# A change to a kernel

A Trainium2 kernel in raw Bass. Each change is traced through the code before it is run; then its result is given, and at the end why.

## The inputs

From the reference program:

~~~python
kernel_name = 'mk_cond_seq_d2_seqx_r8_4e81e3'
~~~

The reference program's inputs, by name, type and shape:

~~~text
x: float32 [2, 512, 144]
cond_1152: float32 [2, 144]
L0_cond_w_adaln: float32 [144, 864]
L0_cond_b_adaln: float32 [864]
L0_cond_w_qkv: float32 [144, 432]
L0_cond_b_qkv: float32 [432]
L0_cond_w_proj: float32 [144, 144]
L0_cond_b_proj: float32 [144]
L0_cond_w_gate: float32 [144, 4]
L0_cond_w1: float32 [4, 144, 576]
L0_cond_b1: float32 [4, 576]
L0_cond_w2: float32 [4, 576, 144]
L0_cond_b2: float32 [4, 144]
L1_cond_w_qkv: float32 [144, 432]
L1_cond_b_qkv: float32 [432]
L1_cond_w_proj: float32 [144, 144]
L1_cond_b_proj: float32 [144]
L1_cond_w_fc1: float32 [144, 576]
L1_cond_b_fc1: float32 [576]
L1_cond_w_fc2: float32 [576, 144]
L1_cond_b_fc2: float32 [144]
L1_cond_w_ada: float32 [144, 864]
L1_cond_b_ada: float32 [864]
~~~

## The kernel

This version passes the check below. Parts that the changes do not touch are left out, as marked.

~~~python
from contextlib import ExitStack
import concourse.bass as bass
from concourse import mybir
F32 = mybir.dt.float32
BF16 = mybir.dt.bfloat16
I32 = mybir.dt.int32
ALU = mybir.AluOpType
ACT = mybir.ActivationFunctionType
AX = mybir.AxisListType
P = 128
B, N, C = 2, 512, 144
NT = N // P
NH, HD = 16, 9
NP = NH // 2
CR = C - P
E, HID = 4, 4 * C
CH = E * HID // P
E2 = E // 2
CHH = CH // 2
CH1 = -(-HID // P)
L = 2
EPS = 1e-6
SCALE = HD ** -0.5
PARTS = 3
PAIRS = 6
PROWS = PAIRS * HD
MPARTS = 2
SROWS = PROWS + MPARTS
HALF = 64
QRUNS = ((0, 0, 3), (1, 3, 2), (2, 5, 1))
KRUNS = ((0, 3), (3, 2), (5, 1))
G = 4
HG = NH // G
OW = 32
LEAD = 14
STACK = {0: ((0, 2), (16, 1), (32, 0)), 1: ((49, 1), (65, 0)), 2: ((82, 0),)}
BIAS_ROWS = (48, 81, 98)
ROWS = 99
MASK1, MASK2 = 49, 82
WCOLS = {}
# ... lines 41 to 45 left out
WN = _at
UNITS = NP * NT
GU = 2 * NT
def attention(first, last, after, done=0):
    s = []
    total = UNITS * last + UNITS
    unit = [UNITS * first + done]
    def maximum():
        u = unit[0]
        if u >= total:
            return []
        unit[0] += 1
        out = [("max", u)]
        if u % GU == 0 and u > UNITS * first:
            out += [("msplit", u // GU - 1, 0)]
        if u % GU == 1 and u > UNITS * first + 1:
            out += [("msplit", u // GU - 1, 1), ("mturn", u // GU - 1)]
        if u == total - 1:
            out += [("msplit", u // GU, 0), ("msplit", u // GU, 1), ("mturn", u // GU)]
        return out
    while unit[0] < UNITS * first + LEAD:
        s += maximum()
    before = None
    for n in range(first, last + 1):
        for g in range(HG):
            for k in range(NT):
                s += [("slot", n, g, k, 0)] + maximum() + [("slot", n, g, k, 1)] + maximum()
                if before is not None:
                    s += [("sum",) + before]
                    if before[2] == NT - 1:
                        s += [("ocopy",) + before[:2]]
                    if before[2] == 0 and before[:2] != (first, 0):
                        prev = HG * before[0] + before[1] - 1
                        s += [("oturn", prev // HG, prev % HG)]
                before = (n, g, k)
                s += after.get((n, g, k), [])
    s += [("sum",) + before, ("ocopy",) + before[:2], ("oturn",) + before[:2]]
    return s
def qkv(l, b):
    return [("qk", l, b, c) for c in (2, 0, 1)] + [("v", l, b, k) for k in range(NT // 2)]
def moe(b, tail):
    s = [("fc1", b, 0, 0, CHH)]
    s += [("fc2", b, e, j) for e in range(E2) for j in range(2)]
    s += [("fc1", b, 1, 0, CHH)]
    s += [("fc2", b, E2 + e, j) for e in range(E2) for j in range(2)]
    return s + tail
def schedule():
    s = [("ada", 0, 0), ("ln", 0, 0, 0), ("ada", 0, 1), ("ada", 0, 2), ("turn", 0, 0, "qkv"), ("ln", 0, 1, 0)]
    s += qkv(0, 0) + [("turn", 0, 1, "qkv"), ("ada", 1, 0), ("ada", 1, 1)] + qkv(0, 1) + [("ada", 1, 2)]
    after = {(1, 0, 3): [("osplit", 0, 0)], (1, 1, 0): [("turn", 0, 0, "proj")],
             (1, 1, 2): [("proj", 0, 0), ("ln", 0, 0, 1)],
             (1, 3, 0): [("turn", 0, 0, "mlp")], (1, 3, 1): [("gate", 0)]}
    s += attention(0, 1, after)
    s += [("osplit", 0, 1), ("turn", 0, 1, "proj"), ("proj", 0, 1), ("ln", 0, 1, 1)]
    s += moe(0, [("addmoe", 0)])
    s += [("turn", 0, 1, "mlp"), ("gate", 1), ("ln", 1, 0, 0)]
    m1 = moe(1, [("addmoe", 1)])
    s += m1[:3] + [("turn", 1, 0, "qkv")] + m1[3:5] + qkv(1, 0) + m1[5:]
    s += [("ln", 1, 1, 0)]
    after = {(2, 0, 3): [("turn", 1, 1, "qkv")], (2, 1, 0): [("qk", 1, 1, 2)], (2, 1, 1): [("qk", 1, 1, 0)],
             (2, 1, 2): [("qk", 1, 1, 1)], (2, 1, 3): [("v", 1, 1, 0)], (2, 2, 0): [("v", 1, 1, 1)],
             (3, 0, 3): [("osplit", 1, 0)], (3, 1, 0): [("turn", 1, 0, "proj")],
             (3, 1, 2): [("proj", 1, 0), ("ln", 1, 0, 1)],
             (3, 3, 0): [("turn", 1, 0, "mlp")]}
    s += attention(2, 3, after)
    s += [("osplit", 1, 1), ("mlp1", 0, 0, 1), ("turn", 1, 1, "proj"), ("proj", 1, 1), ("ln", 1, 1, 1),
          ("mlp1", 0, 1, CH1), ("mlp2", 0, 0), ("mlp2", 0, 1), ("turn", 1, 1, "mlp"),
          ("mlp1", 1, 0, CH1), ("mlp2", 1, 0), ("mlp2", 1, 1)]
    return s
SCHED = schedule()
LATE0, LATE1 = 10, 6
PIECES = (((0, 2), (2, NP)), ((0, 4), (4, NP)), ((0, 2), (2, NP)), ((0, 4), (4, NP)))
LOADS = 8
def banks_used(stage):
    kind = stage[0]
# ... lines 121 to 124 left out
    if kind in ("qk", "v", "mturn"):
        return 0, 1
    if kind in ("fc1", "mlp1"):
        return 0, stage[-1] - stage[-2]
    if kind == "slot":
        return 0, 2
    if kind in ("max", "oturn", "proj", "gate", "fc2", "mlp2"):
        return 1, 0
    return 0, 0
S_AT, T_AT = [0], [0]
# ... lines 135 to 138 left out
WHERE = {_stage: _i for _i, _stage in enumerate(SCHED)}
assert len(WHERE) == len(SCHED)
def t_end(*stage):
    return T_AT[WHERE[stage] + 1]
def s_end(*stage):
    return S_AT[WHERE[stage] + 1]
def scores_ended(n):
    return t_end("slot", n, HG - 1, NT - 1, 1)
def hidden_parts(e):
    lo, parts = (e % E2) * HID, []
    while lo < (e % E2 + 1) * HID:
        hi = min((lo // P + 1) * P, (e % E2 + 1) * HID)
        parts.append((lo // P, lo % P, lo % P + hi - lo))
        lo = hi
    return parts
def hidden_made(i, c):
    for j in range(i - 1, -1, -1):
        if SCHED[j][0] in ("fc1", "mlp1") and SCHED[j][-2] <= c < SCHED[j][-1]:
            return T_AT[j] + c - SCHED[j][-2] + 1
def build(nc, t, out):
    ctx = ExitStack()
    with ctx:
        def sb(name, shape, dt=F32):
            return ctx.enter_context(nc.sbuf_tensor(name, shape, dt))
        def sem(name):
            return ctx.enter_context(nc.semaphore(name))
        S_BANKS = [ctx.enter_context(nc.psum_tensor(f"sbank{i}", [P, 2, 512], F32)) for i in range(2)]
        T_BANKS = [ctx.enter_context(nc.psum_tensor(f"tbank{i}", [P, 512], F32)) for i in range(3)]
        O_BANK = ctx.enter_context(nc.psum_tensor("obank", [P, 512], F32))
        NS, NTB = len(S_BANKS), len(T_BANKS)
        qk_dram = nc.dram_tensor("qk_parts", (B * L, 2, PROWS, NH, N), BF16, kind="Internal").ap()
        mod_dram = nc.dram_tensor("modulation", (L, 3, B, 2, C), F32, kind="Internal").ap()
        ident = sb("ident", [P, P])
# ... lines 172 to 175 left out
        before = sb("before", [P, E, E])
# ... lines 177 to 179 left out
        wproj = [sb(f"wproj{l}", [P, C]) for l in range(L)]
# ... lines 181 to 206 left out
        Qs = [sb(f"Qs{b}", [P, NP, N], BF16) for b in range(B)]
        Ks = [sb(f"Ks{b}", [P, NP, N], BF16) for b in range(B)]
        Va = [sb(f"Va{b}", [P, NT, NH, OW]) for b in range(B)]
        probs = sb("prob", [P, 2, G, N])
        oT = sb("oT", [P, 2, N])
        nmax = sb("nmax", [P, 2, 2, GU])
        mpart = sb("mpart", [P, 2, 2, MPARTS, GU], BF16)
        mT = sb("mT", [2 * MPARTS * GU, 2, P], BF16)
        rec = [sb(f"rec{i}", [P, NT, G]) for i in range(2)]
        big = sb("big", [P, CHH * N])
        hmid = big[:, :].rearrange("p (c n) -> p c n", n=N)
# ... lines 218 to 225 left out
        lg = sb("lg", [P, NT, E])
# ... lines 227 to 233 left out
        attn = sb("attn", [P, NT, C])
# ... lines 235 to 243 left out
        s_full, s_free = sem("s_full"), sem("s_free")
# ... lines 245 to 254 left out
        qk_split = sem("qk_split")
        qk_out = [sem(f"qk_out{n}") for n in range(B * L)]
        qk_in = [[sem(f"qk_in{n}_{i}") for i in range(len(PIECES[n]))] for n in range(B * L)]
        m_first = sem("m_first")
        m_split = sem("m_split")
        m_in = [sem(f"m_in{i}") for i in range(4)]
        p_used = sem("p_used")
        o_copied = sem("o_copied")
        x_ready = sem("x_ready")
# ... lines 264 to 270 left out
        def _(sp):
            def row(v):
                return v.rearrange("(a n) -> a n", a=1)
# ... lines 274 to 304 left out
            for i, stage in enumerate(SCHED):
# ... lines 306 to 339 left out
                if stage[0] == "slot" and stage[4] == 0 and late:
                    if not waited[0]:
                        sp.wait_ge(mod_out, 16 * (3 * L - 1))
                        waited[0] = True
                    done, place, source = late.pop(0)
                    sp.dma_start(place, source).then_inc(done, 16)
                if stage[0] == "mturn":
# ... lines 347 to 349 left out
                    for par in range(2):
                        r = HALF * par + PROWS
                        sp.dma_start(Qs[b][r:r + MPARTS, hp:hp + 2, :],
                                     mT[MPARTS * GU * par:MPARTS * GU * (par + 1), m % 2, :]).then_inc(m_in[m % 4], 16)
        @block.gpsimd
        def _(pool):
            G_ = nc.gpsimd
# ... lines 357 to 360 left out
            def load_raw(name):
                done = ld_raw[name != "qkv0"]
                w, bias = sources[name]
                a, n = WCOLS[name]
                for rows in STACK.values():
                    lo, k = rows[0][0], len(rows)
                    if name == "w1":
                        for e in range(E):
                            src = t[w][e, P:C, :].unsqueeze(0).to_broadcast([k, CR, HID])
                            pool.dma_start(wraw[lo:lo + k * CR, a + e * HID:a + (e + 1) * HID], src).then_inc(done, 16)
                    else:
                        src = t[w][P:C, :].unsqueeze(0).to_broadcast([k, CR, n])
                        pool.dma_start(wraw[lo:lo + k * CR, a:a + n], src).then_inc(done, 16)
                for r in BIAS_ROWS:
                    if bias is not None:
                        src = t[bias].rearrange("e h -> (e h)") if name == "w1" else t[bias]
                        pool.dma_start(wraw[r:r + 1, a:a + n], src.rearrange("(o n) -> o n", o=1)).then_inc(done, 16)
            step = [0]
            def link(ins):
                step[0] += 1
                ins.then_inc(pool_step, 1)
                pool.wait_ge(pool_step, step[0])
            def split_weights(a, n):
                raw, stk = wraw[:, a:a + n], wstk[:, a:a + n]
                link(G_.tensor_copy(stk, raw))
                link(G_.tensor_scalar(stk, stk, mask1[0:ROWS, 0:1], 0.0, ALU.mult, ALU.add))
                link(G_.tensor_tensor(raw, raw, stk, ALU.add))
                link(G_.tensor_copy(stk, raw))
                link(G_.tensor_scalar(stk, stk, mask2[0:ROWS, 0:1], 0.0, ALU.mult, ALU.add))
                return G_.tensor_tensor(stk, raw, stk, ALU.add)
# ... lines 391 to 403 left out
            G_.affine_select(out=before[:, :, :], in_=before[:, :, :], compare_op=ALU.is_gt, fill=0.0, base=0,
                             pattern=[[1, E], [-1, E]], channel_multiplier=0).then_inc(c_ready, 1)
            pool.wait_ge(c_ready, 1)
            pool.wait_ge(ld_raw[0], 16 * 6)
            split_weights(*WCOLS["qkv0"]).then_inc(w_split, 1)
            pool.wait_ge(w_split, 1)
            for name in sources:
                if name != "qkv0":
                    load_raw(name)
            pool.wait_ge(ld_raw[1], 16 * (5 * 3 + 3 * E + 5 * 3))
            pool.wait_ge(qk_split, 3)
            for name, last in (("proj0", "gate"), ("w1", "w1"), ("qkv1", "fc1")):
                a = WCOLS[name][0]
                split_weights(a, sum(WCOLS[last]) - a).then_inc(w_split, 1)
        @block.vector
        def _(dve):
            V = nc.vector
            step = [0]
            def signal(ins):
                step[0] += 1
                ins.then_inc(dve_step, 1)
                return step[0]
            def link(ins):
                dve.wait_ge(dve_step, signal(ins))
            def take(at):
                dve.wait_ge(s_full, at + 1)
                return S_BANKS[at % NS]
            turned = {b: [s for s in SCHED if s[0] == "turn" and s[2] == b] for b in range(B)}
            prepared = [0, 0]
            def natural_free(b):
                if prepared[b]:
                    dve.wait_ge(t_full, t_end(*turned[b][prepared[b] - 1]))
                prepared[b] += 1
# ... lines 437 to 455 left out
            def heads_innermost(l):
                a = WCOLS[f"qkv{l}"][0]
                for src, dst in ((wqkv[l][:, :], wqk[l][:, :]), (wstk[:, a:a + 3 * C], wqk_stk[l][:, :])):
                    for w in range(2):
                        heads = src[:, w * C:(w + 1) * C].rearrange("p (i a d) -> p d a i", a=2, d=HD)
                        for par in range(2):
                            to = dst[:, w * P:(w + 1) * P].rearrange("p (d a i) -> p d a i", a=2, i=NP)
                            V.tensor_copy(to[:, :, par], heads[:, 0:HD - 1, par])
                        lo = 2 * P + w * NH
                        ins = V.tensor_copy(dst[:, lo:lo + NH].rearrange("p (a i) -> p a i", a=2),
                                            heads[:, HD - 1])
                ins.then_inc(w_ready, 1)
# ... lines 468 to 480 left out
                def centre(tiles):
                    for k in tiles:
                        ins = V.scalar_tensor_tensor(hN[b][:, k, :], x[:, b, k, :], mv[:, b, k, 0:1],
                                                     mod[l][:, b, scale, :], ALU.subtract, ALU.mult)
                    return ins
# ... lines 486 to 524 left out
            def advance():
                while beside:
                    if next(beside[0], "ended") != "ended":
                        return
                    beside.pop(0)
            def finish():
                while beside:
                    advance()
            def gate_rows(l, b, gate):
                return mod[l][:, b, gate, :].unsqueeze(1).to_broadcast([P, NT, C])
            def split_chunk(c, copied):
                rows = (P, P, 2 * NH)[c]
                f, q = qkf[0:rows, c, :], qkp[0:rows, c, :, :]
                dve.wait_ge(t_free, copied)
                done = signal(V.tensor_tensor(f, f, q[:, 0, :], ALU.subtract))
                yield
                dve.wait_ge(dve_step, done)
                done = signal(V.tensor_copy(q[:, 1, :], f))
                yield
                dve.wait_ge(dve_step, done)
                V.tensor_tensor(q[:, 2, :], f, q[:, 1, :], ALU.subtract).then_inc(qk_split, 1)
# ... lines 546 to 558 left out
            def add_gated(l, b):
                done = signal(V.tensor_tensor(y[b][:, :, :], y[b][:, :, :], gate_rows(l, b, 5), ALU.mult))
                yield
                dve.wait_ge(dve_step, done)
                ins = V.tensor_tensor(x[:, b], x[:, b], y[b][:, :, :], ALU.add)
                if l:
                    ins.then_inc(x_ready, 1)
                    return
                done = signal(ins)
                yield
                dve.wait_ge(dve_step, done)
# ... lines 570 to 580 left out
            for i, stage in enumerate(SCHED):
# ... lines 582 to 620 left out
                elif kind == "proj":
                    _, l, b = stage
                    finish()
                    dve.wait_ge(mod_in[l][1], 16)
                    bank = take(s_at)
                    V.tensor_tensor(attn[:, :, :].rearrange("p (i t) c -> p i t c", i=2),
                                    bank[:, :, 0:2 * C].rearrange("p i (t c) -> p i t c", t=2),
                                    gate_rows(l, b, 2).rearrange("p (i t) c -> p i t c", i=2),
                                    ALU.mult).then_inc(s_free, 1)
                    dve.wait_ge(s_free, s_at + 1)
                    link(V.tensor_tensor(x[:, b], x[:, b], attn[:, :, :], ALU.add))
                elif kind == "gate":
                    b = stage[1]
                    bank = take(s_at)
                    V.tensor_copy(lg[:, :, :], bank[:, 0, 0:NT * E].rearrange("p (t e) -> p t e", e=E))\
                        .then_inc(s_free, 1)
                    dve.wait_ge(s_free, s_at + 1)
                    me = lg[:, :, :].unsqueeze(3).to_broadcast([P, NT, E, E])
                    other = lg[:, :, :].unsqueeze(2).to_broadcast([P, NT, E, E])
# ... lines 640 to 652 left out
                    V.tensor_tensor(cw[b][:, :, :], gex[:, :, :], gsum[:, :].unsqueeze(2).to_broadcast([P, NT, E]),
                                    ALU.mult).then_inc(cw_ready, 1)
                    beside.append(bias_of_experts(b))
                elif kind == "fc1":
# ... lines 657 to 661 left out
                elif kind == "fc2":
# ... lines 663 to 665 left out
                    elif j == 0:
                        dve.wait_ge(s_free, s_at)
                    bank = take(s_at)
                    for k in range(2):
                        ins = V.scalar_tensor_tensor(y[b][:, 2 * j + k, :], bank[:, k, 0:C],
                                                     cw[b][:, 2 * j + k, e:e + 1], y[b][:, 2 * j + k, :],
                                                     ALU.mult, ALU.add)
                    ins.then_inc(s_free, 1)
                    for _ in range(6):
                        advance()
                elif kind == "addmoe":
                    b = stage[1]
                    dve.wait_ge(s_free, s_at)
                    beside.append(add_gated(0, b))
                    finish()
                elif kind == "mlp2":
                    _, b, j = stage
                    tiles = slice(2 * j, 2 * j + 2)
                    bank = take(s_at)
                    V.tensor_tensor(y[b][:, tiles, :], bank[:, :, 0:C],
                                    bfc2[:, :].unsqueeze(1).to_broadcast([P, 2, C]), ALU.add).then_inc(s_free, 1)
                    dve.wait_ge(s_free, s_at + 1)
                    link(V.tensor_tensor(y[b][:, tiles, :], y[b][:, tiles, :], gate_rows(1, b, 5)[:, tiles, :], ALU.mult))
                    V.tensor_tensor(x[:, b, tiles, :], x[:, b, tiles, :], y[b][:, tiles, :], ALU.add)\
# ... lines 690 to 692 left out
                elif kind == "max":
                    u = stage[1]
                    m, j = u // GU, u % GU
                    if j == 0 and m >= 2:
                        dve.wait_ge(m_split, m - 1)
                    bank = take(s_at)
                    V.tensor_reduce(nmax[:, m % 2, :, j:j + 1], bank[:, :, :], AX.X, ALU.max,
                                    negate=True).then_inc(s_free, 1)
                    advance()
                elif kind == "msplit":
                    _, m, second = stage
                    if second:
                        dve.wait_ge(m_first, m + 1)
                        V.tensor_tensor(mpart[:, m % 2, :, 1, :], nmax[:, m % 2, :, :], mpart[:, m % 2, :, 0, :],
                                        ALU.subtract).then_inc(m_split, 1)
                    else:
                        if m >= 2:
                            dve.wait_ge(t_full, t_end("mturn", m - 2))
                        dve.wait_ge(s_free, s_end("max", GU * m + GU - 1))
                        V.tensor_copy(mpart[:, m % 2, :, 0, :], nmax[:, m % 2, :, :]).then_inc(m_first, 1)
                elif kind == "oturn":
                    _, n, g = stage
                    b = n % B
                    o = take(s_at)[:, 0, :].rearrange("p (t g w) -> p t g w", t=NT, g=G)
                    of = rec[g % 2][:, :, :]
                    link(V.reciprocal(of, o[:, :, :, HD]))
                    dst = oN[b][:, :, g * G * HD:(g + 1) * G * HD].rearrange("p t (g d) -> p t g d", d=HD)
                    V.tensor_tensor(dst, o[:, :, :, 0:HD], of.unsqueeze(3).to_broadcast([P, NT, G, HD]),
                                    ALU.mult).then_inc(s_free, 1)
                    if g == HG - 1:
                        dve.wait_ge(s_free, s_at + 1)
        @block.scalar
        def _(act):
            A = nc.scalar
            def take(at):
                act.wait_ge(t_full, at + 1)
                return T_BANKS[at % NTB]
            act.dma_start(cT[:, :], t["cond_1152"][:, 0:P].rearrange("b c -> c b"),
                          allow_slow_non_contiguous=True).then_inc(ld_c, 16)
            act.dma_start(cTr[:, :], t["cond_1152"][:, P:C].rearrange("b c -> c b"),
                          allow_slow_non_contiguous=True).then_inc(ld_c, 16)
            for i, stage in enumerate(SCHED):
                kind, t_at = stage[0], T_AT[i]
                if kind == "ada":
                    _, l, part = stage
                    if stage[1:] == (0, 0):
                        act.wait_ge(ld_c, 32)
                        A.activation(ex[:, :], cT[:, :], ACT.Exp, scale=-1.0).then_inc(silu_exp, 1)
                        A.activation(exr[:, :], cTr[:, :], ACT.Exp, scale=-1.0).then_inc(silu_exp, 1)
# ... lines 742 to 760 left out
                elif kind == "qk":
# ... lines 762 to 767 left out
                    A.activation(qkf[0:rows, c, :], bank[0:rows, :], ACT.Copy)
                    A.activation(qkp[0:rows, c, 0, :], bank[0:rows, :], ACT.Copy).then_inc(t_free, 1)
                elif kind == "v":
                    _, l, b, k = stage
                    n = B * l + b
                    if n < B:
                        act.wait_ge(v_ready[n], 1)
                    else:
                        act.wait_ge(p_used, NT * HG * (n - 1))
                    bank = take(t_at)
                    A.activation(Va[b][:, 2 * k:2 * k + 2, :, 0:HD],
                                 bank[:, 0:2 * C].rearrange("p (t h d) -> p t h d", t=2, d=HD),
                                 ACT.Copy).then_inc(t_free, 1)
                elif kind == "gate":
                    b = stage[1]
                    act.wait_ge(logit_ready, b + 1)
                    if b:
                        act.wait_ge(cw_ready, b)
                    A.activation(gex[:, :, :], lg[:, :, :], ACT.Exp).then_inc(gate_exp, 1)
                elif kind in ("fc1", "mlp1"):
                    lo, hi = stage[-2:]
                    prev = [j for j in range(i) if SCHED[j][0] in ("fc2", "mlp2")]
                    if prev and lo == 0:
                        act.wait_ge(s_full, S_AT[prev[-1] + 1])
                    if kind == "fc1" and stage[1:] == (0, 0, 0, CHH):
                        act.wait_ge(w_split, 4)
                    for c in range(lo, hi):
                        rows = P if kind == "fc1" else min(P, HID - c * P)
                        bank = take(t_at + c - lo)
                        A.activation(hmid[0:rows, c, :], bank[0:rows, :], ACT.Gelu_apprx_tanh).then_inc(t_free, 1)
                elif kind == "slot":
                    _, n, g, k, half = stage
                    done = NT * (HG * n + g) + k
                    if done >= 2 and half == 0:
                        act.wait_ge(p_used, done - 1)
                    for j in range(2):
                        bank = take(t_at + j)
                        A.activation(probs[:, k % 2, 2 * half + j, :], bank[:, :], ACT.Exp, scale=SCALE)\
                            .then_inc(t_free, 1)
                elif kind == "mturn":
                    m = stage[1]
                    if m >= 2:
                        act.wait_ge(m_in[(m - 2) % 4], 32 * ((m - 2) // 4 + 1))
                    bank = take(t_at)
                    A.activation(mT[:, m % 2, :], bank[0:2 * MPARTS * GU, 0:P // 2].bitcast(BF16), ACT.Copy)\
                        .then_inc(t_free, 1)
                elif kind == "ocopy":
                    _, n, g = stage
                    gn = HG * n + g
                    act.wait_ge(p_used, NT * (gn + 1))
                    if gn >= 2:
                        act.wait_ge(s_full, s_end("oturn", (gn - 2) // HG, (gn - 2) % HG))
                    A.activation(oT[:, gn % 2, :], O_BANK[:, :], ACT.Copy).then_inc(o_copied, 1)
            stores = [(s[1], s[2]) for s in SCHED if s[0] == "mlp2"]
            for at, (b, j) in enumerate(stores):
                tiles = slice(2 * j, 2 * j + 2)
                act.wait_ge(x_ready, at + 1)
                act.dma_start(out[b].rearrange("(t p) c -> p t c", p=P)[:, tiles, :],
                              x[:, b, tiles, :]).then_inc(stored, 16)
            act.wait_ge(stored, 16 * len(stores))
        @block.tensor
        def _(pe):
            M = nc.tensor
            turns = [0, 0]
            def fill_s(at):
                if at >= NS:
                    pe.wait_ge(s_free, at - NS + 1)
                return S_BANKS[at % NS]
            def fill_t(at):
                if at >= NTB:
                    pe.wait_ge(t_free, at - NTB + 1)
                return T_BANKS[at % NTB]
            def stacked(name, lo, hi):
                a, _ = WCOLS[name]
                return wstk[:, a + lo:a + hi]
            for i, stage in enumerate(SCHED):
# ... lines 844 to 873 left out
                elif kind == "qk":
# ... lines 875 to 882 left out
                    M.matmul(bank[0:cols, :], wqk_stk[l][:, lo:lo + cols], s[:, :],
                             start=False, stop=True).then_inc(t_full, 1)
                elif kind == "v":
                    _, l, b, k2 = stage
                    h, s = hT["a", b], hS["a", b]
                    pe.wait_ge(*((ld_qkv, 16) if l == 0 else (ld_w[1], 16 * LATE1)))
                    bank = fill_t(t_at)
                    for k in range(2):
# ... lines 891 to 896 left out
                elif kind == "proj":
                    _, l, b = stage
                    h, s = hT["a", b], hS["a", b]
                    pe.wait_ge(t_free, t_end("turn", l, b, "proj"))
                    pe.wait_ge(w_split, 2 if l == 0 else 4)
                    pe.wait_ge(ld_w[l], 16 * (LATE1 if l else LATE0))
                    bank = fill_s(s_at)
                    for k in range(NT):
                        at, to = slice(k * P, (k + 1) * P), bank[:, k // 2, k % 2 * C:(k % 2 + 1) * C]
                        M.matmul(to, h[:, at], wproj[l][:, :], start=True, stop=False)
                        ins = M.matmul(to, s[:, at], stacked(f"proj{l}", 0, C), start=False, stop=True)
                    ins.then_inc(s_full, 1)
                elif kind == "gate":
                    b = stage[1]
                    h, s = hT["b", b], hS["b", b]
                    pe.wait_ge(t_free, t_end("turn", 0, b, "mlp"))
                    bank = fill_s(s_at)
                    for k in range(NT):
                        at, to = slice(k * P, (k + 1) * P), bank[:, 0, k * E:(k + 1) * E]
                        M.matmul(to, h[:, at], wgate[:, :], start=True, stop=False)
                        ins = M.matmul(to, s[:, at], stacked("gate", 0, E), start=False, stop=True)
                    ins.then_inc(s_full, 1)
                elif kind in ("fc1", "mlp1"):
                    b = stage[1]
                    h, s = hT["b", b], hS["b", b]
                    name, w, base = ("w1", w1, CHH * stage[2]) if kind == "fc1" else ("fc1", wfc1, 0)
                    first, last = stage[-2:]
                    pe.wait_ge(w_split, 3 if kind == "fc1" else 4)
                    pe.wait_ge(t_free, t_end("turn", 0 if kind == "fc1" else 1, b, "mlp"))
                    for c in range(first, last):
                        rows = P if kind == "fc1" else min(P, HID - c * P)
# ... lines 928 to 932 left out
                elif kind in ("fc2", "mlp2"):
# ... lines 934 to 939 left out
                    for k in range(2):
                        at = slice((2 * j + k) * P, (2 * j + k + 1) * P)
                        for c, lo, hi in parts:
                            if k == 0:
                                pe.wait_ge(t_free, hidden_made(i, c))
                            if kind == "fc2":
                                chunk = CHH * (stage[2] // E2) + c
                                w = w2[lo:hi, chunk * C:(chunk + 1) * C]
                            else:
                                w = wfc2[lo:hi, c, :]
                            ins = M.matmul(bank[:, k, 0:C], hmid[lo:hi, c, at], w,
                                           start=(c == parts[0][0]), stop=(c == parts[-1][0]))
                    ins.then_inc(s_full, 1)
                elif kind == "max":
                    u = stage[1]
                    n, hp, k = u // UNITS, u % UNITS // NT, u % NT
                    b, at = n % B, slice(k * P, (k + 1) * P)
                    for piece, (lo, _) in enumerate(PIECES[n]):
                        if k == 0 and hp == lo:
                            pe.wait_ge(qk_in[n][piece], 16 * LOADS)
                    bank = fill_s(s_at)
                    for par in range(2):
                        rows = slice(HALF * par, HALF * par + PROWS)
                        ins = M.matmul(bank[:, par, :], Qs[b][rows, hp, at], Ks[b][rows, hp, :], start=True, stop=True)
                    ins.then_inc(s_full, 1)
                elif kind == "mturn":
                    m = stage[1]
                    pe.wait_ge(m_split, m + 1)
                    view = fill_t(t_at)[0:2 * MPARTS * GU, 0:P // 2].bitcast(BF16)
                    M.transpose(view, mpart[:, m % 2].rearrange("p a i u -> p (a i u)"), identb[:, :])\
                        .then_inc(t_full, 1)
                elif kind == "slot":
                    _, n, g, k, half = stage
                    b, hp, at = n % B, 2 * g + half, slice(k * P, (k + 1) * P)
                    if k == 0 and half == 0:
                        m = HG * n + g
                        pe.wait_ge(m_in[m % 4], 32 * (m // 4 + 1))
                    for par in range(2):
                        rows = slice(HALF * par, HALF * par + SROWS)
                        bank = fill_t(t_at + par)
                        M.matmul(bank[:, :], Ks[b][rows, hp, at], Qs[b][rows, hp, :],
                                 start=True, stop=True).then_inc(t_full, 1)
                elif kind == "sum":
                    _, n, g, k = stage
                    b, gn = n % B, HG * n + g
                    if k == 0 and gn:
                        pe.wait_ge(o_copied, gn)
                    pe.wait_ge(t_free, t_end("slot", n, g, k, 1))
                    for j in range(G):
                        ins = M.matmul(O_BANK[OW * j:OW * (j + 1), :], Va[b][:, k, G * g + j, :],
# ... lines 990 to 992 left out
                elif kind == "oturn":
                    _, n, g = stage
                    gn = HG * n + g
                    pe.wait_ge(o_copied, gn + 1)
                    bank = fill_s(s_at)
                    for q in range(NT):
                        ins = M.transpose(bank[:, 0, q * P:(q + 1) * P], oT[:, gn % 2, q * P:(q + 1) * P], ident[:, :])
                    ins.then_inc(s_full, 1)
def kernel(**inputs):
    import numpy as _np
    import concourse.bacc as _bacc
    from concourse import mybir as _mybir
    from concourse.bass_utils import run_bass_kernel_spmd as _run
    nc = _bacc.Bacc("TRN2", target_bir_lowering=False, num_devices=1)
    arrays, args = {}, {}
    for name, value in inputs.items():
        a = _np.ascontiguousarray(value)
        arrays[f"in_{name}_dram"] = a
        args[name] = nc.dram_tensor(f"in_{name}_dram", a.shape, _mybir.dt.from_np(a.dtype),
                                    kind="ExternalInput").ap()
    out = nc.dram_tensor("out_0_dram", (B, N, C), F32, kind="ExternalOutput").ap()
    build(nc, args, out)
    r = _run(nc, [arrays], core_ids=[0])
    return r.results[0]["out_0_dram"]
~~~

## The check

Each version is built for the chip and then run in the instruction-level simulator with its race detector on. The run must end, and the outputs must be finite and agree with the reference within bounds. A version can fail by a data race, a semaphore race, a deadlock, NaN or inf, wrong values, a read of memory that it has not written, or a refusal by the build. The simulator fills memory that was never written with NaN and refuses most reads of bytes that still belong to an earlier tile.

## Change 1, to the kernel above

~~~diff
--- before.py
+++ after.py
@@ -46,72 +46,108 @@
 WN = _at
 UNITS = NP * NT
 GU = 2 * NT
-def attention(first, last, after, done=0):
-    s = []
-    total = UNITS * last + UNITS
-    unit = [UNITS * first + done]
-    def maximum():
-        u = unit[0]
-        if u >= total:
-            return []
-        unit[0] += 1
-        out = [("max", u)]
-        if u % GU == 0 and u > UNITS * first:
-            out += [("msplit", u // GU - 1, 0)]
-        if u % GU == 1 and u > UNITS * first + 1:
-            out += [("msplit", u // GU - 1, 1), ("mturn", u // GU - 1)]
-        if u == total - 1:
-            out += [("msplit", u // GU, 0), ("msplit", u // GU, 1), ("mturn", u // GU)]
-        return out
-    while unit[0] < UNITS * first + LEAD:
-        s += maximum()
-    before = None
-    for n in range(first, last + 1):
-        for g in range(HG):
-            for k in range(NT):
-                s += [("slot", n, g, k, 0)] + maximum() + [("slot", n, g, k, 1)] + maximum()
-                if before is not None:
-                    s += [("sum",) + before]
-                    if before[2] == NT - 1:
-                        s += [("ocopy",) + before[:2]]
-                    if before[2] == 0 and before[:2] != (first, 0):
-                        prev = HG * before[0] + before[1] - 1
-                        s += [("oturn", prev // HG, prev % HG)]
-                before = (n, g, k)
-                s += after.get((n, g, k), [])
-    s += [("sum",) + before, ("ocopy",) + before[:2], ("oturn",) + before[:2]]
-    return s
-def qkv(l, b):
-    return [("qk", l, b, c) for c in (2, 0, 1)] + [("v", l, b, k) for k in range(NT // 2)]
-def moe(b, tail):
-    s = [("fc1", b, 0, 0, CHH)]
-    s += [("fc2", b, e, j) for e in range(E2) for j in range(2)]
-    s += [("fc1", b, 1, 0, CHH)]
-    s += [("fc2", b, E2 + e, j) for e in range(E2) for j in range(2)]
-    return s + tail
+SLOTS = [(g, k) for g in range(HG) for k in range(NT)]
+def qk(l, b):
+    return [("qk", l, b, c) for c in (2, 0, 1)]
+def v(l, b):
+    return [("v", l, b, k) for k in range(NT // 2)]
+class Order:
+    def __init__(self):
+        self.s = []
+        self.unit = 0
+        self.behind = []
+        self.pending = None
+    def add(self, *stages):
+        self.s += stages
+    def maxima(self, count):
+        for _ in range(count):
+            u = self.unit
+            self.unit += 1
+            self.add(("max", u))
+            self.turn_maxima()
+            if u % GU == GU - 1:
+                m = u // GU
+                self.behind = [[("msplit", m, 0)], [("msplit", m, 1), ("mturn", m)]]
+    def turn_maxima(self):
+        if self.behind:
+            self.add(*self.behind.pop(0))
+    def slot(self, n, i, units=0):
+        g, k = SLOTS[i]
+        for half in range(2):
+            self.add(("slot", n, g, k, half))
+            self.turn_maxima()
+            self.maxima(units // 2)
+        self.sums()
+        self.pending = (n, g, k)
+    def sums(self):
+        if self.pending is None:
+            return
+        n, g, k = self.pending
+        self.pending = None
+        self.add(("sum", n, g, k))
+        if k == NT - 1:
+            self.add(("ocopy", n, g))
+        if k == 0 and g:
+            self.add(("oturn", n, g - 1))
+    def sums_end(self, n):
+        self.sums()
+        self.add(("oturn", n, HG - 1))
+def fc1(b, half, lo, hi):
+    return ("fc1", b, half, lo, hi)
+def fc2(b, e, j):
+    return ("fc2", b, e, j)
 def schedule():
-    s = [("ada", 0, 0), ("ln", 0, 0, 0), ("ada", 0, 1), ("ada", 0, 2), ("turn", 0, 0, "qkv"), ("ln", 0, 1, 0)]
-    s += qkv(0, 0) + [("turn", 0, 1, "qkv"), ("ada", 1, 0), ("ada", 1, 1)] + qkv(0, 1) + [("ada", 1, 2)]
-    after = {(1, 0, 3): [("osplit", 0, 0)], (1, 1, 0): [("turn", 0, 0, "proj")],
-             (1, 1, 2): [("proj", 0, 0), ("ln", 0, 0, 1)],
-             (1, 3, 0): [("turn", 0, 0, "mlp")], (1, 3, 1): [("gate", 0)]}
-    s += attention(0, 1, after)
-    s += [("osplit", 0, 1), ("turn", 0, 1, "proj"), ("proj", 0, 1), ("ln", 0, 1, 1)]
-    s += moe(0, [("addmoe", 0)])
-    s += [("turn", 0, 1, "mlp"), ("gate", 1), ("ln", 1, 0, 0)]
-    m1 = moe(1, [("addmoe", 1)])
-    s += m1[:3] + [("turn", 1, 0, "qkv")] + m1[3:5] + qkv(1, 0) + m1[5:]
-    s += [("ln", 1, 1, 0)]
-    after = {(2, 0, 3): [("turn", 1, 1, "qkv")], (2, 1, 0): [("qk", 1, 1, 2)], (2, 1, 1): [("qk", 1, 1, 0)],
-             (2, 1, 2): [("qk", 1, 1, 1)], (2, 1, 3): [("v", 1, 1, 0)], (2, 2, 0): [("v", 1, 1, 1)],
-             (3, 0, 3): [("osplit", 1, 0)], (3, 1, 0): [("turn", 1, 0, "proj")],
-             (3, 1, 2): [("proj", 1, 0), ("ln", 1, 0, 1)],
-             (3, 3, 0): [("turn", 1, 0, "mlp")]}
-    s += attention(2, 3, after)
-    s += [("osplit", 1, 1), ("mlp1", 0, 0, 1), ("turn", 1, 1, "proj"), ("proj", 1, 1), ("ln", 1, 1, 1),
-          ("mlp1", 0, 1, CH1), ("mlp2", 0, 0), ("mlp2", 0, 1), ("turn", 1, 1, "mlp"),
-          ("mlp1", 1, 0, CH1), ("mlp2", 1, 0), ("mlp2", 1, 1)]
-    return s
+    o = Order()
+    o.add(("ada", 0, 0), ("ln", 0, 0, 0), ("ada", 0, 1), ("ada", 0, 2), ("turn", 0, 0, "qkv"))
+    o.add(*qk(0, 0), *v(0, 0), ("ln", 0, 1, 0), ("turn", 0, 1, "qkv"), ("ada", 1, 0), ("ada", 1, 1))
+    o.add(*qk(0, 1), *v(0, 1), ("ada", 1, 2))
+    o.maxima(LEAD)
+    for i in range(16):
+        o.slot(0, i, 2)
+    beside = {1: [("osplit", 0, 0)], 2: [("turn", 0, 0, "proj")], 3: [("proj", 0, 0), ("ln", 0, 0, 1)],
+              6: [("turn", 0, 0, "mlp")], 7: [("gate", 0)], 8: [fc1(0, 0, 0, 5)], 9: [fc1(0, 0, 5, CHH)],
+              10: [fc2(0, 0, 0)], 11: [fc2(0, 0, 1)], 12: [fc2(0, 1, 0)], 13: [fc1(0, 1, 0, 4)],
+              14: [fc2(0, 1, 1)], 15: [fc1(0, 1, 4, CHH)]}
+    for i in range(16):
+        o.slot(1, i, 2 if o.unit < 2 * UNITS else 0)
+        if i == 0:
+            o.add(("oturn", 0, HG - 1))
+        o.add(*beside.get(i, []))
+    o.add(fc2(0, 2, 0))
+    o.sums_end(1)
+    o.add(fc2(0, 2, 1), ("osplit", 0, 1), ("turn", 0, 1, "proj"), fc2(0, 3, 0), ("proj", 0, 1), ("ln", 0, 1, 1),
+          fc2(0, 3, 1), ("addmoe", 0), ("turn", 0, 1, "mlp"), ("ln", 1, 0, 0), ("gate", 1))
+    o.add(fc1(1, 0, 0, 5), ("turn", 1, 0, "qkv"), *qk(1, 0), fc1(1, 0, 5, CHH), *v(1, 0))
+    o.add(fc2(1, 0, 0), fc2(1, 0, 1), fc2(1, 1, 0))
+    for stage in (fc1(1, 1, 0, 4), fc2(1, 1, 1), fc1(1, 1, 4, CHH)):
+        o.maxima(4)
+        o.add(stage)
+    o.maxima(2)
+    o.add(fc2(1, 2, 0))
+    beside = {0: [fc2(1, 2, 1)], 1: [fc2(1, 3, 0)], 2: [fc2(1, 3, 1), ("addmoe", 1), ("ln", 1, 1, 0)],
+              6: [("turn", 1, 1, "qkv")], 7: [("qk", 1, 1, 2)], 8: [("qk", 1, 1, 0)], 9: [("qk", 1, 1, 1)],
+              10: [("v", 1, 1, 0)], 11: [("v", 1, 1, 1)]}
+    for i in range(16):
+        o.slot(2, i, 2 if o.unit < 3 * UNITS else 0)
+        o.add(*beside.get(i, []))
+    o.sums_end(2)
+    o.maxima(2)
+    o.add(("osplit", 1, 0))
+    o.maxima(2)
+    o.add(("turn", 1, 0, "proj"))
+    o.maxima(2)
+    o.add(("proj", 1, 0), ("ln", 1, 0, 1))
+    o.maxima(LEAD - 6)
+    beside = {1: [("turn", 1, 0, "mlp")], 3: [("mlp1", 0, 0, 3)], 5: [("mlp1", 0, 3, CH1)], 7: [("mlp2", 0, 0)],
+              9: [("mlp2", 0, 1)]}
+    for i in range(16):
+        o.slot(3, i, 2 if o.unit < 4 * UNITS else 0)
+        o.add(*beside.get(i, []))
+    o.sums_end(3)
+    o.add(("osplit", 1, 1), ("turn", 1, 1, "proj"), ("proj", 1, 1), ("ln", 1, 1, 1), ("turn", 1, 1, "mlp"),
+          ("mlp1", 1, 0, CH1), ("mlp2", 1, 0), ("mlp2", 1, 1))
+    assert o.unit == 4 * UNITS
+    return o.s
 SCHED = schedule()
 LATE0, LATE1 = 10, 6
 PIECES = (((0, 2), (2, NP)), ((0, 4), (4, NP)), ((0, 2), (2, NP)), ((0, 4), (4, NP)))
@@ -128,7 +164,9 @@
         return 0, stage[-1] - stage[-2]
     if kind == "slot":
         return 0, 2
-    if kind in ("max", "oturn", "proj", "gate", "fc2", "mlp2"):
+    if kind in ("max", "proj"):
+        return 2, 0
+    if kind in ("oturn", "gate", "fc2", "mlp2"):
         return 1, 0
     return 0, 0
 S_AT, T_AT = [0], [0]
@@ -155,6 +193,11 @@
     for j in range(i - 1, -1, -1):
         if SCHED[j][0] in ("fc1", "mlp1") and SCHED[j][-2] <= c < SCHED[j][-1]:
             return T_AT[j] + c - SCHED[j][-2] + 1
+def hidden_read(i, c):
+    for j in range(i - 1, -1, -1):
+        stage = SCHED[j]
+        if stage[0] == "mlp2" and c < CH1 or stage[0] == "fc2" and c in [p[0] for p in hidden_parts(stage[2])]:
+            return S_AT[j + 1]
 def build(nc, t, out):
     ctx = ExitStack()
     with ctx:
@@ -162,8 +205,8 @@
             return ctx.enter_context(nc.sbuf_tensor(name, shape, dt))
         def sem(name):
             return ctx.enter_context(nc.semaphore(name))
-        S_BANKS = [ctx.enter_context(nc.psum_tensor(f"sbank{i}", [P, 2, 512], F32)) for i in range(2)]
-        T_BANKS = [ctx.enter_context(nc.psum_tensor(f"tbank{i}", [P, 512], F32)) for i in range(3)]
+        S_BANKS = [ctx.enter_context(nc.psum_tensor(f"sbank{i}", [P, 512], F32)) for i in range(3)]
+        T_BANKS = [ctx.enter_context(nc.psum_tensor(f"tbank{i}", [P, 512], F32)) for i in range(4)]
         O_BANK = ctx.enter_context(nc.psum_tensor("obank", [P, 512], F32))
         NS, NTB = len(S_BANKS), len(T_BANKS)
         qk_dram = nc.dram_tensor("qk_parts", (B * L, 2, PROWS, NH, N), BF16, kind="Internal").ap()
@@ -257,7 +300,7 @@
         qk_in = [[sem(f"qk_in{n}_{i}") for i in range(len(PIECES[n]))] for n in range(B * L)]
         m_first = sem("m_first")
         m_split = sem("m_split")
-        m_in = [sem(f"m_in{i}") for i in range(4)]
+        m_in = [sem(f"m_in{i}") for i in range(2 * HG)]
         p_used = sem("p_used")
         o_copied = sem("o_copied")
         x_ready = sem("x_ready")
@@ -350,7 +393,7 @@
                     for par in range(2):
                         r = HALF * par + PROWS
                         sp.dma_start(Qs[b][r:r + MPARTS, hp:hp + 2, :],
-                                     mT[MPARTS * GU * par:MPARTS * GU * (par + 1), m % 2, :]).then_inc(m_in[m % 4], 16)
+                                     mT[MPARTS * GU * par:MPARTS * GU * (par + 1), m % 2, :]).then_inc(m_in[m % len(m_in)], 16)
         @block.gpsimd
         def _(pool):
             G_ = nc.gpsimd
@@ -411,7 +454,7 @@
                 if name != "qkv0":
                     load_raw(name)
             pool.wait_ge(ld_raw[1], 16 * (5 * 3 + 3 * E + 5 * 3))
-            pool.wait_ge(qk_split, 3)
+            pool.wait_ge(qk_split, 6)
             for name, last in (("proj0", "gate"), ("w1", "w1"), ("qkv1", "fc1")):
                 a = WCOLS[name][0]
                 split_weights(a, sum(WCOLS[last]) - a).then_inc(w_split, 1)
@@ -622,17 +665,16 @@
                     _, l, b = stage
                     finish()
                     dve.wait_ge(mod_in[l][1], 16)
-                    bank = take(s_at)
-                    V.tensor_tensor(attn[:, :, :].rearrange("p (i t) c -> p i t c", i=2),
-                                    bank[:, :, 0:2 * C].rearrange("p i (t c) -> p i t c", t=2),
-                                    gate_rows(l, b, 2).rearrange("p (i t) c -> p i t c", i=2),
-                                    ALU.mult).then_inc(s_free, 1)
-                    dve.wait_ge(s_free, s_at + 1)
+                    for i2 in range(2):
+                        bank, tiles = take(s_at + i2), slice(2 * i2, 2 * i2 + 2)
+                        V.tensor_tensor(attn[:, tiles, :], bank[:, 0:2 * C].rearrange("p (t c) -> p t c", t=2),
+                                        gate_rows(l, b, 2)[:, tiles, :], ALU.mult).then_inc(s_free, 1)
+                    dve.wait_ge(s_free, s_at + 2)
                     link(V.tensor_tensor(x[:, b], x[:, b], attn[:, :, :], ALU.add))
                 elif kind == "gate":
                     b = stage[1]
                     bank = take(s_at)
-                    V.tensor_copy(lg[:, :, :], bank[:, 0, 0:NT * E].rearrange("p (t e) -> p t e", e=E))\
+                    V.tensor_copy(lg[:, :, :], bank[:, 0:NT * E].rearrange("p (t e) -> p t e", e=E))\
                         .then_inc(s_free, 1)
                     dve.wait_ge(s_free, s_at + 1)
                     me = lg[:, :, :].unsqueeze(3).to_broadcast([P, NT, E, E])
@@ -667,7 +709,7 @@
                         dve.wait_ge(s_free, s_at)
                     bank = take(s_at)
                     for k in range(2):
-                        ins = V.scalar_tensor_tensor(y[b][:, 2 * j + k, :], bank[:, k, 0:C],
+                        ins = V.scalar_tensor_tensor(y[b][:, 2 * j + k, :], bank[:, k * C:(k + 1) * C],
                                                      cw[b][:, 2 * j + k, e:e + 1], y[b][:, 2 * j + k, :],
                                                      ALU.mult, ALU.add)
                     ins.then_inc(s_free, 1)
@@ -682,7 +724,7 @@
                     _, b, j = stage
                     tiles = slice(2 * j, 2 * j + 2)
                     bank = take(s_at)
-                    V.tensor_tensor(y[b][:, tiles, :], bank[:, :, 0:C],
+                    V.tensor_tensor(y[b][:, tiles, :], bank[:, 0:2 * C].rearrange("p (t c) -> p t c", t=2),
                                     bfc2[:, :].unsqueeze(1).to_broadcast([P, 2, C]), ALU.add).then_inc(s_free, 1)
                     dve.wait_ge(s_free, s_at + 1)
                     link(V.tensor_tensor(y[b][:, tiles, :], y[b][:, tiles, :], gate_rows(1, b, 5)[:, tiles, :], ALU.mult))
@@ -695,9 +737,10 @@
                     m, j = u // GU, u % GU
                     if j == 0 and m >= 2:
                         dve.wait_ge(m_split, m - 1)
-                    bank = take(s_at)
-                    V.tensor_reduce(nmax[:, m % 2, :, j:j + 1], bank[:, :, :], AX.X, ALU.max,
-                                    negate=True).then_inc(s_free, 1)
+                    for par in range(2):
+                        bank = take(s_at + par)
+                        V.tensor_reduce(nmax[:, m % 2, par, j:j + 1], bank[:, :], AX.X, ALU.max,
+                                        negate=True).then_inc(s_free, 1)
                     advance()
                 elif kind == "msplit":
                     _, m, second = stage
@@ -713,7 +756,7 @@
                 elif kind == "oturn":
                     _, n, g = stage
                     b = n % B
-                    o = take(s_at)[:, 0, :].rearrange("p (t g w) -> p t g w", t=NT, g=G)
+                    o = take(s_at)[:, :].rearrange("p (t g w) -> p t g w", t=NT, g=G)
                     of = rec[g % 2][:, :, :]
                     link(V.reciprocal(of, o[:, :, :, HD]))
                     dst = oN[b][:, :, g * G * HD:(g + 1) * G * HD].rearrange("p t (g d) -> p t g d", d=HD)
@@ -786,13 +829,12 @@
                     A.activation(gex[:, :, :], lg[:, :, :], ACT.Exp).then_inc(gate_exp, 1)
                 elif kind in ("fc1", "mlp1"):
                     lo, hi = stage[-2:]
-                    prev = [j for j in range(i) if SCHED[j][0] in ("fc2", "mlp2")]
-                    if prev and lo == 0:
-                        act.wait_ge(s_full, S_AT[prev[-1] + 1])
-                    if kind == "fc1" and stage[1:] == (0, 0, 0, CHH):
+                    if kind == "fc1" and stage[1:4] == (0, 0, 0):
                         act.wait_ge(w_split, 4)
                     for c in range(lo, hi):
                         rows = P if kind == "fc1" else min(P, HID - c * P)
+                        if hidden_read(i, c):
+                            act.wait_ge(s_full, hidden_read(i, c))
                         bank = take(t_at + c - lo)
                         A.activation(hmid[0:rows, c, :], bank[0:rows, :], ACT.Gelu_apprx_tanh).then_inc(t_free, 1)
                 elif kind == "slot":
@@ -807,7 +849,7 @@
                 elif kind == "mturn":
                     m = stage[1]
                     if m >= 2:
-                        act.wait_ge(m_in[(m - 2) % 4], 32 * ((m - 2) // 4 + 1))
+                        act.wait_ge(m_in[(m - 2) % len(m_in)], 32 * ((m - 2) // len(m_in) + 1))
                     bank = take(t_at)
                     A.activation(mT[:, m % 2, :], bank[0:2 * MPARTS * GU, 0:P // 2].bitcast(BF16), ACT.Copy)\
                         .then_inc(t_free, 1)
@@ -900,19 +942,21 @@
                     pe.wait_ge(t_free, t_end("turn", l, b, "proj"))
                     pe.wait_ge(w_split, 2 if l == 0 else 4)
                     pe.wait_ge(ld_w[l], 16 * (LATE1 if l else LATE0))
-                    bank = fill_s(s_at)
-                    for k in range(NT):
-                        at, to = slice(k * P, (k + 1) * P), bank[:, k // 2, k % 2 * C:(k % 2 + 1) * C]
-                        M.matmul(to, h[:, at], wproj[l][:, :], start=True, stop=False)
-                        ins = M.matmul(to, s[:, at], stacked(f"proj{l}", 0, C), start=False, stop=True)
-                    ins.then_inc(s_full, 1)
+                    for i2 in range(2):
+                        bank = fill_s(s_at + i2)
+                        for k in range(2):
+                            at = slice((2 * i2 + k) * P, (2 * i2 + k + 1) * P)
+                            to = bank[:, k * C:(k + 1) * C]
+                            M.matmul(to, h[:, at], wproj[l][:, :], start=True, stop=False)
+                            ins = M.matmul(to, s[:, at], stacked(f"proj{l}", 0, C), start=False, stop=True)
+                        ins.then_inc(s_full, 1)
                 elif kind == "gate":
                     b = stage[1]
                     h, s = hT["b", b], hS["b", b]
                     pe.wait_ge(t_free, t_end("turn", 0, b, "mlp"))
                     bank = fill_s(s_at)
                     for k in range(NT):
-                        at, to = slice(k * P, (k + 1) * P), bank[:, 0, k * E:(k + 1) * E]
+                        at, to = slice(k * P, (k + 1) * P), bank[:, k * E:(k + 1) * E]
                         M.matmul(to, h[:, at], wgate[:, :], start=True, stop=False)
                         ins = M.matmul(to, s[:, at], stacked("gate", 0, E), start=False, stop=True)
                     ins.then_inc(s_full, 1)
@@ -947,7 +991,7 @@
                                 w = w2[lo:hi, chunk * C:(chunk + 1) * C]
                             else:
                                 w = wfc2[lo:hi, c, :]
-                            ins = M.matmul(bank[:, k, 0:C], hmid[lo:hi, c, at], w,
+                            ins = M.matmul(bank[:, k * C:(k + 1) * C], hmid[lo:hi, c, at], w,
                                            start=(c == parts[0][0]), stop=(c == parts[-1][0]))
                     ins.then_inc(s_full, 1)
                 elif kind == "max":
@@ -957,11 +1001,11 @@
                     for piece, (lo, _) in enumerate(PIECES[n]):
                         if k == 0 and hp == lo:
                             pe.wait_ge(qk_in[n][piece], 16 * LOADS)
-                    bank = fill_s(s_at)
                     for par in range(2):
                         rows = slice(HALF * par, HALF * par + PROWS)
-                        ins = M.matmul(bank[:, par, :], Qs[b][rows, hp, at], Ks[b][rows, hp, :], start=True, stop=True)
-                    ins.then_inc(s_full, 1)
+                        bank = fill_s(s_at + par)
+                        M.matmul(bank[:, :], Qs[b][rows, hp, at], Ks[b][rows, hp, :],
+                                 start=True, stop=True).then_inc(s_full, 1)
                 elif kind == "mturn":
                     m = stage[1]
                     pe.wait_ge(m_split, m + 1)
@@ -973,7 +1017,7 @@
                     b, hp, at = n % B, 2 * g + half, slice(k * P, (k + 1) * P)
                     if k == 0 and half == 0:
                         m = HG * n + g
-                        pe.wait_ge(m_in[m % 4], 32 * (m // 4 + 1))
+                        pe.wait_ge(m_in[m % len(m_in)], 32 * (m // len(m_in) + 1))
                     for par in range(2):
                         rows = slice(HALF * par, HALF * par + SROWS)
                         bank = fill_t(t_at + par)
@@ -996,7 +1040,7 @@
                     pe.wait_ge(o_copied, gn + 1)
                     bank = fill_s(s_at)
                     for q in range(NT):
-                        ins = M.transpose(bank[:, 0, q * P:(q + 1) * P], oT[:, gn % 2, q * P:(q + 1) * P], ident[:, :])
+                        ins = M.transpose(bank[:, q * P:(q + 1) * P], oT[:, gn % 2, q * P:(q + 1) * P], ident[:, :])
                     ins.then_inc(s_full, 1)
 def kernel(**inputs):
     import numpy as _np
~~~

### Trace

1. The hunks in diff order.
- `attention`/`moe`/`qkv` are replaced by class `Order`; only the stage order in `SCHED` changes.
- `banks_used`: "max" and "proj" take 2 S banks.
- `hidden_read` is new (`hmid` chunks, `s_full`).
- `S_BANKS` becomes 3 of [P,512]; `T_BANKS` becomes 4.
- `m_in` grows to 8 semaphores, with new modulo indices in SP, ACT and PE.
- Pool waits `qk_split` 6 instead of 3.
- DVE proj, gate, fc2, mlp2, max and oturn use 2-D banks; the PE side matches.
- ACT fc1/mlp1: the `prev` wait is replaced by a per-chunk wait, and the `w_split` test becomes `stage[1:4]`.

2. PSUM space. One [P,512] fp32 tensor is 2048 B, one bank. 3 + 4 + 1 (`obank`) = 8 banks, exactly what exists. The old total was 2·2 + 3 + 1 = 8.

3. Does packing two outputs in one bank destroy a partial sum? In fc2, `bank[:, k * C:(k + 1) * C]` runs all of k=0 to `stop`, then k=1 with `start`. The Trainium skill's PSUM page says a first matmul clears bits over the bank, not data, and an open group would lose its sum. The k=0 group is finished by then. Proj runs (start, stop) per k in the same way, and 2·144·4 = 1152 B fits. No partial sum is open.

4. Max. PE fills `s_at` and `s_at + 1` with one `s_full` each; DVE takes both with one `s_free` each, so 2 matches `return 2, 0`. `fill_s(at)` waits `s_free >= at - 2`. The output `nmax[:, m % 2, par, j:j+1]` is [P,1] from [P,512]. `msplit` waits `s_end("max", GU*m+7)`, which counts both increments.

5. Unit trips, GU = 8. `maxima(14)` gives u=0..13. After u=7 `behind` is set; u=8 emits msplit(0,0); u=9 emits msplit(0,1) and mturn 0. Slot i=0 adds u=14,15; slot i=1 emits msplit(1,0), u=16, then msplit(1,1) and mturn 1, ahead of slot i=4, which needs m=1. Batch 0 ends at unit 46. For n=1, i=0..8 reach 64; i=9 emits m=7, needed at i=12. For n=2 the lead is 4+4+4+2 = 14, from 64 to 78; i=0..8 reach 96, and i=9 flushes m=11. For n=3, 2+2+2+8 = 14 reaches 110, and i=0..8 reach 128, so the assertion holds. No `behind` list is overwritten while non-empty.

6. Sums. slot(1,0) finds pending (0,3,3) and adds its sum and ocopy; then `if i == 0` adds oturn(0,3). oturn(1,3), (2,3) and (3,3) come from `sums_end`. `oturn` for g−1 follows the sum with k=0. PE's `o_copied` waits see gn in ascending order, and `ocopy` for gn>=2 waits on oturn gn−2, which stands earlier.

7. `m_in`: m = 0..15 uses each of 8 semaphores twice. Slot m waits 32·(m//8+1); ACT mturn m waits on m−2 in the same form. m+8 is issued long after slot m. All three places use `len(m_in)`.

8. `hmid` reuse. `hidden_parts(0)` covers rows 0..575, chunks 0–4; `hidden_parts(1)` covers 576..1151, chunks 4–8. Can `fc1(0,1,0,4)` overwrite what `fc2(0,1,1)` still reads? It writes chunks 0–3, and e=1 reads 4–8. Chunks 4–8 of half 1 are written by `fc1(0,1,4,9)` after that fc2, waiting `s_full >= S_AT[j+1]`. Batch 1 uses the same order. mlp1 writes 0–4, last read by fc2(1,2,1) and fc2(1,3,1), both found by the backward search. The readers wait on `hidden_made` of the latest writer.

9. The first fc1 is now ("fc1",0,0,0,5). `stage[1:4] == (0,0,0)` matches it, so ACT still waits `w_split` 4 before the first write; the later pieces follow on ACT.

10. Does Pool's `qk_split` 6 block? It needs both (0,0) and (0,1) split. Both qk groups precede attention, and neither split needs `w_split` above 1 in the printed lines. PE first needs `w_split` 2 at proj(0,0), n=1 i=3. If splits sit in `beside`, the 14 lead maxima each call `advance()`.

11. `y` accumulation. fc2 with j=0 waits `s_free >= s_at`, covering both j of the previous expert, since the (e,j) order is kept. `addmoe` waits on the whole count.

12. V for layer 1: n=2 needs `p_used` 16 and n=3 needs 32. v(1,0) stands after all sums of n=0, and v(1,1) at n=2 i=10 stands after sums_end(1).

13. Late loads: one per slot from SP. proj(0,0) now follows slot 19 where it followed slot 22, and LATE0 + LATE1 = 16.

14. DVE `beside` progress. Stages that only queue work depend on `advance()` or `finish()`. qk(1,1) stands at n=2 i=7,8,9, but the last n=2 maxima are at i=8. PE's max 96 then waits `qk_in[3]`. If DVE's qk handler only appends `split_chunk`, the printed stages in between (oturn) never advance it, and the queue would stop. The handler lies in omitted lines, so this cannot be closed or followed. One fact limits it: in the earlier order, max 0 waits `qk_in[0]` with no max before it, so the omitted code must finish splits for (0,0) by some other route.

15. ln(0,0,1) at n=1 i=3 and its turn at i=6 leave 6 advances where the old order left 12. The old tail had ln(1,1,1), then mlp2 stages without a printed `finish()`, then the turn and another mlp2. That suggests some flush tied to ln or turn, in omitted lines. The osplit-to-turn distance is 2 maxima, as before.

16. Weighing. Banks, counts, chunk hazards and semaphores close on printed lines. The riskiest new access is the ACT overwrite of `hmid` inside attention, closed by `act.wait_ge(s_full, hidden_read(i, c))`. The open risk is a hang from unfinished `beside` work before max 96, which rests on unseen lines. The forecast is a pass, with deadlock as the main alternative.

Verdict before the run: it passes the check (chance of passing: 62 in 100).

### Result

The version deadlocked.

~~~text
DeadlockException: Deadlock detected!
simulate(): machine quiescent with 13 timeline(s) still parked — deadlock:
  Core 0: PE waits for SP, SP waits for DVE, DVE waits for PE.
  Core 0: PE is stuck at I-4577 (EventSemaphore, just before kernel.py:1024): m_in3 (Sem152) is 32 and must be >= 64. SP I-237 (DMACopy, kernel.py:395) would add 16, but comes 9 instructions after I-226, where SP is stuck; 1 more instruction would add to it.
  Core 0: SP is stuck at I-226 (DMACopy, kernel.py:364): qk_split (Sem134) is 9 and must be >= 10. DVE I-1551 (TensorTensor, kernel.py:588) would add 1, but comes 7 instructions after I-1537, where DVE is stuck; 2 more instructions would add to it.
~~~

## Trying a fix

Step 14: SP's `qk_split` 10 is the first layer-1, batch-1 split, unfinished after max 95; DVE likely waits at oturn(2,2). The block falls earlier, at slot 12's `m_in3` 64 (mturn 11). Queued work must finish before DVE waits on a PE step that depends on it; mlp2 after ln(1,1,1) needs it too.

~~~diff
--- before.py
+++ after.py
@@ -724,4 +724,5 @@
                     _, b, j = stage
                     tiles = slice(2 * j, 2 * j + 2)
+                    finish()
                     bank = take(s_at)
                     V.tensor_tensor(y[b][:, tiles, :], bank[:, 0:2 * C].rearrange("p (t c) -> p t c", t=2),
@@ -757,4 +758,5 @@
                     _, n, g = stage
                     b = n % B
+                    finish()
                     o = take(s_at)[:, :].rearrange("p (t g w) -> p t g w", t=NT, g=G)
                     of = rec[g % 2][:, :, :]
~~~

`finish()` in oturn(2,1) drains the first two chunks and in oturn(2,2) the third, each before `take` waits on PE, so SP can reach mturn 11 and later fill `qk_in` for max 96. Split waits name earlier ACT copies, so no cycle appears there. No bank or count changes. The risks are a wait in a left-out generator and a second fault in the unexecuted batch-3 tail; passing is likelier than not. Chance of passing: 77 in 100.

The patched version passed the check.

The run confirms that draining before `oturn` waits on PE ends this deadlock; no chip was tried. It is a cure; it also ends whatever other work is queued at each `oturn`, such as what remains of `bias_of_experts(0)` at `oturn` (1, 1), and how much that is rests on left-out lines. That the qk stage on DVE queues `split_chunk` on `beside` is inferred too, since its lines are left out; the message and the pass fit it. "mlp2 after ln(1,1,1) needs it too" guesses at left-out lines; no run tested that hunk alone, so it is unproven. "batch-3 tail" is wrong: `B` is 2, and n=3 is layer 1, batch 1.

## Why change 1 failed

The rule comes from the code and the message: work that another engine awaits has to end before its own engine waits on a step that depends on it, and a blocked wait on in-order SP holds back later copies. The earlier order kept it because its maxima, each with an `advance()`, ran on through n=2 after the qk stages. A chip would likely hang too (not run).

The trace in hindsight. Step 14 found the queue that stops but did not follow it through. It saw that "the printed stages in between (oturn) never advance it", then limited this by max 0, which "waits `qk_in[0]` with no max before it". That place has different stages around it and says nothing of i=9 onward in n=2. Counting calls would have shown the fault: `split_chunk` yields twice and so needs three, and in the printed lines only the two maxima of slot i=8 stand between `("qk", 1, 1, 2)` and `oturn` (2, 2), whose PE stage comes after the blocked slot 12.

Step 5 placed m=11 at i=9 and step 7 checked its counts, but neither set `mturn` 11 beside the qk stage two slots earlier in the same SP loop. Step 14's own cycle at max 96 would come later than the one reported. Step 16 then ranked the hang below a pass although step 14 had left it open. Its claim that semaphores "close on printed lines" is false: SP's wait on `qk_split` stands in left-out lines.

Step 15 is wrong in its 12: the old maxima for n=1 end at slot (1, 2, 0), so the old order left 4 calls between ln(0,0,1) and its turn. Its 6 is right, so the new order leaves more calls there, not fewer. Step 1 is wrong that "only the stage order in `SCHED` changes": the diff also cuts the fc1 stages into pieces and moves the cut in mlp1, as step 9 shows for the first fc1.

To carry over. When a schedule change alters where generator-driven work is advanced, count the calls that advance it between the place where each piece is queued and its engine's first wait that depends on it; a piece with some number of yields needs one call more, besides one for each yield left in earlier queued pieces. Then check what stands behind the wait for that piece on every in-order queue that makes one.
